# A change to a kernel

A Trainium2 kernel in Tile for eight cores. Each change is traced through the code before it is run; then its result is given, and at the end why.

## The reference

~~~python
import numpy as np
import jax
import jax.numpy as jnp
def _softmax(x, axis=-1):
    return jax.nn.softmax(x, axis=axis)
def _gelu(x):
    return jax.nn.gelu(x, approximate=True)
def _silu(x):
    return jax.nn.silu(x)
def _sigmoid(x):
    return jax.nn.sigmoid(x)
def _layernorm(x, axis=-1, eps=1e-05):
    m = jnp.mean(x, axis=axis, keepdims=True)
    v = jnp.var(x, axis=axis, keepdims=True)
    return (x - m) / jnp.sqrt(v + eps)
def _scatter_add(tgt, idx, src, axis=0):
    return tgt.at[idx].add(src)
def _segment_sum(src, seg, n):
    return jax.ops.segment_sum(src, seg, n)
kernel_name = 'mk_flamingo_gated_d1_seqx_r4_bcc993'
def setup_float32(seed: int=0):
    np.random.seed(seed)
    _w = jnp.asarray
    def _rec_inputs():
        import jax
        import jax.numpy as jnp
        _rk = jax.random.key(0)
        x = -0.000125 + 0.9999 * jax.random.normal(jax.random.fold_in(_rk, 1), (4, 512, 512), jnp.float32)
        _lenS = 512 - jax.random.randint(jax.random.fold_in(_rk, 7), (4,), 0, max(1, 512 // 4) + 1, jnp.int32)
        _lenS2 = 512 - jax.random.randint(jax.random.fold_in(_rk, 8), (4,), 0, max(1, 512 // 4) + 1, jnp.int32)
        fside_BxS2xS2_0 = -3.05549e-07 + 0.0199987 * jax.random.normal(jax.random.fold_in(_rk, 11), (4, 512, 512), jnp.float32)
        _ctx_1024P = jax.random.normal(jax.random.fold_in(_rk, 12), (4, 16, 256), jnp.float32)
        _ctx_1024c = jax.random.dirichlet(jax.random.fold_in(_rk, 512), 0.3 * jnp.ones((16,), jnp.float32), (4, 512))
        _ctx_1024t = jnp.einsum('bsk,bkd->bsd', _ctx_1024c, _ctx_1024P)
        _ctx_1024t = _ctx_1024t * jax.lax.rsqrt(jnp.mean(jnp.square(_ctx_1024t)) + 1e-12) * 0.953939
        ctx_1024 = 6.82029e-06 + 0.0200006 * (_ctx_1024t + 0.3 * jax.random.normal(jax.random.fold_in(_rk, 612), (4, 512, 256), jnp.float32))
        _g = jax.random.normal(jax.random.fold_in(_rk, 9001), (2, 1), jnp.float32)
        _g = jnp.sign(_g) * jnp.maximum(jnp.abs(_g), 1.0) + (_g == 0) * 1.0
        g_xattn = _g[0]
        g_ffn = _g[1]
        return (x, fside_BxS2xS2_0, ctx_1024, g_xattn, g_ffn)
    x, fside_BxS2xS2_0, ctx_1024, g_xattn, g_ffn = _rec_inputs()
    def _L0_xattn_setup():
        import jax, jax.numpy as jnp
        import numpy as np
        EPS = 1e-06
        QMAX = 127.0
        def _smooth_quant_linear(x, w):
            amax_x = jnp.max(jnp.abs(x), axis=0)
            amax_w = jnp.max(jnp.abs(w), axis=0)
            s = jnp.sqrt(jnp.maximum(amax_x, EPS) / jnp.maximum(amax_w, EPS))
            s = jnp.maximum(s, EPS)
            xs = x / s
            ws = w * s
            x_scale = jnp.maximum(jnp.max(jnp.abs(xs), axis=-1, keepdims=True), EPS) / QMAX
            w_scale = jnp.maximum(jnp.max(jnp.abs(ws), axis=-1, keepdims=True), EPS) / QMAX
            x_q = jnp.clip(jnp.round(xs / x_scale), -QMAX, QMAX)
            w_q = jnp.clip(jnp.round(ws / w_scale), -QMAX, QMAX)
            return x_q @ w_q.T * x_scale * w_scale.T
        def _expert_forward(xe, guw, dw):
            h = _smooth_quant_linear(xe, guw)
            gate, up = jnp.split(h, 2, axis=-1)
            a = jax.nn.silu(gate) * up
            return _smooth_quant_linear(a, dw)
        key = jax.random.key(0)
        k1, k2, k3 = jax.random.split(key, 3)
        E, T, D, I = (8, 512, 512, 256)
        x = jax.random.normal(k1, (E, T, D), dtype=jnp.float32)
        gate_up_weight = jax.random.normal(k2, (E, 2 * I, D), dtype=jnp.float32) * 0.02
        down_weight = jax.random.normal(k3, (E, D, I), dtype=jnp.float32) * 0.02
        return {'x': x, 'gate_up_weight': gate_up_weight, 'down_weight': down_weight}
    _L0_xattn_all = _L0_xattn_setup()
    _L0_xattn_in = {k: v for k, v in _L0_xattn_all.items() if k in ()}
    del _L0_xattn_all
    def _L0_ffn_setup():
        import jax, jax.numpy as jnp
        import numpy as np
        TOP_K = 2
        key = jax.random.key(0)
        ks = jax.random.split(key, 5)
        B, S, D, M, E = (4, 512, 512, 512, 8)
        x = jax.random.normal(ks[0], (B, S, D), dtype=jnp.float32)
        gate_kernel = jax.random.normal(ks[1], (D, E), dtype=jnp.float32) / np.sqrt(D)
        wi_0 = jax.random.normal(ks[2], (E, D, M), dtype=jnp.float32) / np.sqrt(D)
        wi_1 = jax.random.normal(ks[3], (E, D, M), dtype=jnp.float32) / np.sqrt(D)
        wo = jax.random.normal(ks[4], (E, M, D), dtype=jnp.float32) / np.sqrt(M)
        return {'x': x, 'gate_kernel': gate_kernel, 'wi_0': wi_0, 'wi_1': wi_1, 'wo': wo}
    _L0_ffn_all = _L0_ffn_setup()
    _L0_ffn_in = {k: v for k, v in _L0_ffn_all.items() if k in ('gate_kernel', 'wi_0', 'wi_1', 'wo')}
    del _L0_ffn_all
    return {'x': x, 'fside_BxS2xS2_0': fside_BxS2xS2_0, 'ctx_1024': ctx_1024, 'g_xattn': g_xattn, 'g_ffn': g_ffn, 'L0_ffn_gate_kernel': _L0_ffn_in['gate_kernel'], 'L0_ffn_wi_0': _L0_ffn_in['wi_0'], 'L0_ffn_wi_1': _L0_ffn_in['wi_1'], 'L0_ffn_wo': _L0_ffn_in['wo']}
def reference_float32(x, fside_BxS2xS2_0, ctx_1024, g_xattn, g_ffn, L0_ffn_gate_kernel, L0_ffn_wi_0, L0_ffn_wi_1, L0_ffn_wo):
    import jax
    import jax.numpy as jnp
    def _L0_xattn_ref(x, gate_up_weight, down_weight):
        import jax, jax.numpy as jnp
        import numpy as np
        EPS = 1e-06
        QMAX = 127.0
        def _smooth_quant_linear(x, w):
            amax_x = jnp.max(jnp.abs(x), axis=0)
            amax_w = jnp.max(jnp.abs(w), axis=0)
            s = jnp.sqrt(jnp.maximum(amax_x, EPS) / jnp.maximum(amax_w, EPS))
            s = jnp.maximum(s, EPS)
            xs = x / s
            ws = w * s
            x_scale = jnp.maximum(jnp.max(jnp.abs(xs), axis=-1, keepdims=True), EPS) / QMAX
            w_scale = jnp.maximum(jnp.max(jnp.abs(ws), axis=-1, keepdims=True), EPS) / QMAX
            x_q = jnp.clip(jnp.round(xs / x_scale), -QMAX, QMAX)
            w_q = jnp.clip(jnp.round(ws / w_scale), -QMAX, QMAX)
            return x_q @ w_q.T * x_scale * w_scale.T
        def _expert_forward(xe, guw, dw):
            h = _smooth_quant_linear(xe, guw)
            gate, up = jnp.split(h, 2, axis=-1)
            a = jax.nn.silu(gate) * up
            return _smooth_quant_linear(a, dw)
        return jax.vmap(_expert_forward)(x, gate_up_weight, down_weight)
    def _L0_ffn_ref(x, gate_kernel, wi_0, wi_1, wo):
        import jax, jax.numpy as jnp
        import numpy as np
        TOP_K = 2
        E = gate_kernel.shape[-1]
        gate_logits = jnp.einsum('bsd,de->bse', x, gate_kernel)
        top_k_weights, top_k_indices = jax.lax.top_k(gate_logits, TOP_K)
        top_k_weights = jax.nn.softmax(top_k_weights.astype(jnp.float32), axis=-1).astype(x.dtype)
        combine_w = jnp.sum(jax.nn.one_hot(top_k_indices, E, dtype=x.dtype) * top_k_weights[..., None], axis=-2)
        h0 = jnp.einsum('bsd,edm->bsem', x, wi_0)
        h1 = jnp.einsum('bsd,edm->bsem', x, wi_1)
        h = jax.nn.silu(h0) * h1 * combine_w[..., None]
        out = jnp.einsum('bsem,emd->bsd', h, wo)
        return out
    x = x + jnp.tanh(g_xattn[0]) * _L0_xattn_ref(_layernorm(x, axis=-1), fside_BxS2xS2_0, ctx_1024)
    x = x + jnp.tanh(g_ffn[0]) * _L0_ffn_ref(_layernorm(x, axis=-1), L0_ffn_gate_kernel, L0_ffn_wi_0, L0_ffn_wi_1, L0_ffn_wo)
    return x
_drawn_inputs = setup_float32
def setup_float32(seed=0):
    import zlib
    import numpy as np
    out = dict(_drawn_inputs(seed))
    spreads = {}
    factors = {}
    for name, (base, spread) in spreads.items():
        noise = np.random.default_rng([zlib.crc32(name.encode()), seed]).standard_normal(out[name].shape)
        drawn = base * np.exp(spread * noise) if base else spread * noise
        out[name] = jnp.asarray(drawn.astype(out[name].dtype))
    for name, factor in factors.items():
        out[name] = (out[name] * factor).astype(out[name].dtype)
    return out
def setup_inputs():
    return {k: jnp.asarray(v).astype(jnp.bfloat16) for k, v in setup_float32(0).items()}
def reference(**inputs):
    out = reference_float32(**{k: v.astype(jnp.float32) for k, v in inputs.items()})
    return jax.tree.map(lambda v: v.astype(jnp.bfloat16), out)
~~~

## The kernel

This version passes the check below. Lines that stand in the diff are not repeated here, as marked.

~~~python
import ml_dtypes
import numpy as np
import concourse.bass as bass
from concourse import mybir
from concourse.replica_groups import PhysicalAddress, get_dma_mask_from_physical, logical_to_physical_core_id
F32 = mybir.dt.float32
BF16 = mybir.dt.bfloat16
F16 = mybir.dt.float16
U32 = mybir.dt.uint32
ALU = mybir.AluOpType
AF = mybir.ActivationFunctionType
AX = mybir.AxisListType
EPS = 1e-6
# ... lines 14 to 28 stand in the diff
    nc = tc.nc
    out = outs[0]
    V, S, G, T = nc.vector, nc.scalar, nc.gpsimd, nc.tensor
    P = 128
    ident_np = np.eye(128, dtype=np.float32)
    upper_np = np.triu(np.ones((128, 128), dtype=np.float32), 1)
    iota_np = np.broadcast_to(np.arange(128, dtype=np.float32) - BIG, (128, 128))
    const_np = np.ascontiguousarray(np.concatenate([ident_np, upper_np, iota_np], axis=1).astype(ml_dtypes.bfloat16))
    const_dram = nc.inline_tensor(const_np, "consts")
    with (
        tc.sbuf_pool(name="w", bufs=1) as wp,
        tc.sbuf_pool(name="s", bufs=1) as sp,
        tc.sbuf_pool(name="t", bufs=2) as tp,
# ... lines 42 to 68 stand in the diff
        wload = []
# ... lines 70 to 75 stand in the diff
        phalf = sp.tile([P, 16], F32, name="phalf")
        G.memset(phalf[:, 0:8], 0.5)
        G.memset(phalf[:, 8:16], -0.5)
        magic_t = sp.tile([P, 2], F32, name="magic_t")
        G.memset(magic_t[:, 0:1], MAGIC)
        G.memset(magic_t[:, 1:2], -MAGIC)
# ... lines 82 to 117 stand in the diff
                    lo[:, 1, :].rearrange("p (k a) -> p k a", a=1).to_broadcast([P, nk, 128]),
# ... lines 119 to 271 stand in the diff
            st2 = small(12, "ln2_st")
            mv2 = sp.tile([P, 2, 2], F32, name="ln2_mv")
# ... lines 274 to 289 stand in the diff
                for c in range(4):
                    T.matmul(lg_ps[:, t, :], lhsT=xoT[:, t, c, :], rhs=gk_sb[:, c, :], start=(c == 0), stop=False)
                for c in range(4):
                    T.matmul(lg_ps[:, t, :], lhsT=dlT[:, t, c, :], rhs=gk_sb[:, c, :], start=False, stop=(c == 3))
                V.scalar_tensor_tensor(z[:, t, :], gneg[:], mv2[:, t, 0:1], lg_ps[:, t, :], op0=ALU.mult, op1=ALU.add)
                V.max(vmax[:, t, :], z[:, t, :])
                V.max_index(imax[:, t, :], vmax[:, t, :], z[:, t, :])
            ve2 = small(2, "ve2")
            V.tensor_scalar(ve2[:], mv2[:, :, 1], LN_EPS, None, op0=ALU.add)
            rstd2 = small(2, "rstd2")
            G.tensor_tensor(rstd2[:], ve2[:], phalf[:, 8:10], op=ALU.pow)
            nmr2 = small(2, "nmr2")
            V.scalar_tensor_tensor(nmr2[:], mv2[:, :, 0], -1.0, rstd2[:], op0=ALU.mult, op1=ALU.mult)
            xb = sp.tile([P, 2, 512], BF16, name="xb")
            for t in range(2):
                S.activation(xb[:, t, :], x1[:, t, :], AF.Identity, bias=nmr2[:, t:t + 1], scale=rstd2[:, t:t + 1])
            imf = sp.tile([P, 2, 2], F32, name="imf")
            V.tensor_copy(imf[:], imax[:, :, 0:2])
            oh = sp.tile([P, 2, 2, 8], F32, name="oh")
            for t in range(2):
                for k in range(2):
# ... lines 311 to 321 stand in the diff
            npen = sp.tile([P, 2, 8], F32, name="npen")
            V.tensor_scalar(npen[:], mask[:], BIG, -2.0 * BIG, op0=ALU.mult, op1=ALU.add)
            V.tensor_tensor(pos[:], npen[:], pos_ps[:], op=ALU.add)
            dv = small(2, "dv")
            V.tensor_tensor(dv[:], vmax[:, :, 1], vmax[:, :, 0], op=ALU.subtract)
            dr = small(2, "dr")
            V.tensor_tensor(dr[:], dv[:], rstd2[:], op=ALU.mult)
            th = small(2, "th")
            S.activation(th[:], dr[:], AF.Tanh, scale=0.5)
            cwt = sp.tile([P, 2, 2], F32, name="cwt")
            V.tensor_scalar(cwt[:, 0, :], th[:], -0.5, 0.5, op0=ALU.mult, op1=ALU.add)
            V.tensor_scalar(cwt[:, 1, :], th[:], 0.5, 0.5, op0=ALU.mult, op1=ALU.add)
            V.tensor_scalar(cwt[:], cwt[:], tg[:, 1:2], None, op0=ALU.mult)
            cw = sp.tile([P, 2, 8], F32, name="cw")
            for j in range(2):
                V.tensor_scalar(cw[:, j, :], oh[:, j, 0, :], cwt[:, 0, j:j + 1], None, op0=ALU.mult)
                V.scalar_tensor_tensor(cw[:, j, :], oh[:, j, 1, :], cwt[:, 1, j:j + 1], cw[:, j, :], op0=ALU.mult, op1=ALU.add)
            cmax = small(1, "cmax")
            V.tensor_reduce(cmax[:], cnt_ps[:], axis=AX.X, op=ALU.max)
            over = small(1, "over", U32)
            V.tensor_scalar(over[:], cmax[:], float(C), None, op0=ALU.is_gt)
        s1_pool.__exit__(None, None, None)
        cc_bufs = sp.tile([P, 2, 8, 512], BF16, name="every")
        y2 = [sp.tile([P, 512], BF16, name=f"y2_{k}") for k in range(2)]
        hhs, pTs = [], []
        with tc.psum_pool(name="ps2", bufs=1) as pp:
            for e in range(8):
                pe_ = tp.tile([P, 2, C], BF16, name="pe_", tag="pe_", bufs=3)
                for j in range(2):
                    V.tensor_scalar(pe_[:, j, :], iota_b[:, 0:C], pos[:, j, e:e + 1], None, op0=ALU.is_equal)
                xg_ps = pp.tile([P, 4, C], F32, name="xg_ps", tag="xg", bufs=2)
                for c in range(4):
                    for j in range(2):
                        T.matmul(xg_ps[:, c, :], lhsT=xb[:, j, c * 128:(c + 1) * 128], rhs=pe_[:, j, :], start=(j == 0), stop=(j == 1))
                xg = tp.tile([P, 4, C], BF16, name="xg", tag="xg", bufs=3)
                V.tensor_copy(xg[:], xg_ps[:])
                h0 = pp.tile([P, 4, C], F32, name="h0", tag="h0", bufs=2)
                for m in range(4):
                    for c in range(4):
                        T.matmul(h0[:, m, :], lhsT=wi0[e][:, c, m * 128:(m + 1) * 128], rhs=xg[:, c, :], start=(c == 0), stop=(c == 3))
                sg = tp.tile([P, 4, C], F32, name="sg2", tag="sg2", bufs=2)
                S.activation(sg[:], h0[:], AF.Silu)
                h1 = pp.tile([P, 4, C], F32, name="h1", tag="h1", bufs=2)
                for m in range(4):
                    for c in range(4):
                        T.matmul(h1[:, m, :], lhsT=wi1[e][:, c, m * 128:(m + 1) * 128], rhs=xg[:, c, :], start=(c == 0), stop=(c == 3))
                hh = sp.tile([P, 4, C], BF16, name=f"hh{e}")
                V.tensor_tensor(hh[:], sg[:], h1[:], op=ALU.mult)
                hhs.append(hh)
                pc_ = tp.tile([P, 2, C], BF16, name="pc_", tag="pc_", bufs=3)
                for j in range(2):
                    V.tensor_scalar(pc_[:, j, :], iota_b[:, 0:C], pos[:, j, e:e + 1], cw[:, j, e:e + 1], op0=ALU.is_equal, op1=ALU.mult)
                pT_ps = pp.tile([C, 256], BF16, name="pT_ps", tag="pT", bufs=1)
                for j in range(2):
                    T.transpose(pT_ps[:, j * 128:(j + 1) * 128], pc_[:, j, :], ident_b[:])
                pT = sp.tile([C, 256], BF16, name=f"pT{e}")
                S.copy(pT[:], pT_ps[:])
                pTs.append(pT)
        n_over = nc.values_load(over[0:1, 0:1], min_val=0, max_val=1)
        with tc.If(n_over > 0, preferred_fallthrough_block=False):
            with (
                tc.sbuf_pool(name="ov", bufs=1) as op_,
                tc.psum_pool(name="ps3", bufs=1) as pp,
                tc.For_i(0, 8) as e,
            ):
                wl = []
                for nm in ("wi0", "wi1", "wo"):
                    w_ = op_.tile([P, 4, 512], BF16, name="ov_" + nm)
                    nc.sync.dma_start(out=w_[:], in_=ins[keys[nm]][bass.ds(e, 1)].rearrange("a (c p) m -> p (a c) m", p=P))
                    wl.append(w_)
                psel = op_.tile([P, 2, 2], F32, name="psel")
                V.tensor_copy(psel[:, 0, :], pos[:, :, bass.ds(e, 1)].rearrange("p a b -> p (a b)"))
                V.tensor_copy(psel[:, 1, :], cw[:, :, bass.ds(e, 1)].rearrange("p a b -> p (a b)"))
                for base in (C, C + 128):
                    po = op_.tile([P, 2], F32, name=f"po{base}")
                    V.tensor_scalar(po[:], psel[:, 0, :], -float(base), None, op0=ALU.add)
                    pg = op_.tile([P, 2, 128], BF16, name=f"pg{base}")
                    pc = op_.tile([P, 2, 128], BF16, name=f"pc{base}")
                    for j in range(2):
                        V.tensor_scalar(pg[:, j, :], iota_f[:], po[:, j:j + 1], None, op0=ALU.is_equal)
                        V.tensor_scalar(pc[:, j, :], iota_f[:], po[:, j:j + 1], psel[:, 1, j:j + 1], op0=ALU.is_equal, op1=ALU.mult)
                    xg_ps = pp.tile([P, 4, 128], F32, name="oxg", tag="oxg", bufs=1)
                    for c in range(4):
                        for j in range(2):
                            T.matmul(xg_ps[:, c, :], lhsT=xb[:, j, c * 128:(c + 1) * 128], rhs=pg[:, j, :], start=(j == 0), stop=(j == 1))
                    xg = op_.tile([P, 4, 128], BF16, name=f"oxg{base}")
                    V.tensor_copy(xg[:], xg_ps[:])
                    hp = []
                    for i in range(2):
                        h_ = pp.tile([P, 4, 128], F32, name=f"oh{i}", tag=f"oh{i}", bufs=1)
                        for m in range(4):
                            for c in range(4):
                                T.matmul(h_[:, m, :], lhsT=wl[i][:, c, m * 128:(m + 1) * 128], rhs=xg[:, c, :], start=(c == 0), stop=(c == 3))
                        hp.append(h_)
                    sg = op_.tile([P, 4, 128], F32, name=f"osg{base}")
                    S.activation(sg[:], hp[0][:], AF.Silu)
                    hh = op_.tile([P, 4, 128], BF16, name=f"ohh{base}")
                    V.tensor_tensor(hh[:], sg[:], hp[1][:], op=ALU.mult)
                    yp = pp.tile([P, 512], F32, name="oyp", tag="oyp", bufs=1)
                    for m in range(4):
                        T.matmul(yp[:], lhsT=hh[:, m, :], rhs=wl[2][:, m, :], start=(m == 0), stop=(m == 3))
                    ys = op_.tile([P, 512], BF16, name=f"oys{base}")
                    S.copy(ys[:], yp[:])
                    pT_ps = pp.tile([P, 256], BF16, name="opT", tag="opT", bufs=1)
                    for j in range(2):
                        T.transpose(pT_ps[:, j * 128:(j + 1) * 128], pc[:, j, :], ident_b[:])
                    pT = op_.tile([P, 256], BF16, name=f"opT{base}")
                    S.copy(pT[:], pT_ps[:])
                    for j in range(2):
                        cb = pp.tile([P, 512], F32, name="ocb", tag="ocb", bufs=1)
                        T.matmul(cb[:], lhsT=pT[:, j * 128:(j + 1) * 128], rhs=ys[:], start=True, stop=True)
                        V.tensor_tensor(x1[:, j, :], cb[:], x1[:, j, :], op=ALU.add)
        ov = out.rearrange("b (h j p) (k d) -> k p (b h) j d", p=P, j=2, k=2)
        every = cc_bufs
        with (
            tc.psum_pool(name="ps4", bufs=1) as pp,
            tc.collective(replica_groups=[list(range(8))], shared_outs=[every[:]], sems=2) as cc,
        ):
            for k in range(2):
                comb = [pp.tile([P, 256], F32, name=f"comb{j}", tag=f"comb{j}", bufs=2) for j in range(2)]
                for e in range(8):
                    yp = pp.tile([C, 256], F32, name="yp", tag="yp", bufs=3)
                    for m in range(4):
                        T.matmul(yp[:], lhsT=hhs[e][:, m, :], rhs=wo[e][:, m, k * 256:(k + 1) * 256], start=(m == 0), stop=(m == 3))
                    ys = tp.tile([C, 256], BF16, name="ys", tag="ys", bufs=4)
                    if e % 2:
                        S.copy(ys[:], yp[:])
                    else:
                        V.tensor_copy(ys[:], yp[:])
                    for j in range(2):
                        T.matmul(comb[j][:], lhsT=pTs[e][:, j * 128:(j + 1) * 128], rhs=ys[:], start=(e == 0), stop=(e == 7))
                for j in range(2):
                    V.tensor_tensor(y2[k][:, j * 256:(j + 1) * 256], comb[j][:], x1[:, j, k * 256:(k + 1) * 256], op=ALU.add)
                for arm in tc.SwitchCoreId([mybir.EngineType.Pool, mybir.EngineType.SP], n=128):
                    rank = arm.logical % 8
                    base = arm.logical - rank
                    dst = PhysicalAddress.from_phys(logical_to_physical_core_id(base))
                    if rank:
                        m = get_dma_mask_from_physical(arm.pa.phys, dst.phys)
                        cc.remote_dma(every[:, k, rank, :], y2[k][:], remote_sem=cc.sems[k], pid=dst.pnc, routing_id=dst.rid, dma_engine_mask=m)
                    else:
                        tot = sum(get_dma_mask_from_physical(logical_to_physical_core_id(base + r), dst.phys).bit_count() for r in range(1, 8))
                        nc.sync.dma_start(out=ov[k, :, 0, :, :], in_=y2[k][:].rearrange("p (j d) -> p j d", j=2))
                        if k == 0:
                            cc.wait_entry_barrier(synchronizes=[every[:]])
                        cc.wait_inc(cc.sems[k], tot, acquire=[every[:, k, :, :]])
                        for r in range(1, 8):
                            nc.sync.dma_start(out=ov[k, :, r, :, :], in_=every[:, k, r, :].rearrange("p (j d) -> p j d", j=2))
~~~

## The check

Each version is built for the chip and then run in the instruction-level simulator with its race detector on. The run must end, and the outputs must be finite and agree with the reference within bounds. A version can fail by a data race, a semaphore race, a deadlock, NaN or inf, wrong values, a read of memory that it has not written, or a refusal by the build. The simulator fills memory that was never written with NaN and refuses most reads of bytes that still belong to an earlier tile. Tile gives a tile its slot at its first write; tiles of one tag take their slots in the order in which the code first writes them, while other ready work may be reordered; a deadlock over slots is found when the kernel is built.

## Change 1, to the kernel above

~~~diff
--- before.py
+++ after.py
@@ -14,15 +14,11 @@
 LN_EPS = 1e-5
 MAGIC = 1536.0
 C = 96
-EARLY = 12
+AHEAD = (2, 6, 8, 11)
 BIG = 256.0
 def input_shard_spec():
     ab = ("core_a", "core_b")
-    return {
-        "x": (ab, None, None),
-        "fside_BxS2xS2_0": (ab, None, None),
-        "ctx_1024": (ab, None, None),
-    }
+    return {k: (ab, "hbm", None) for k in ("x", "fside_BxS2xS2_0", "ctx_1024")}
 def phys_of(arm, r):
     return PhysicalAddress.from_phys(logical_to_physical_core_id(arm.logical - arm.logical % 8 + r))
 def kernel(tc, ins, outs):
@@ -42,27 +38,24 @@
     ):
         s1_pool = tc.sbuf_pool(name="s1", bufs=1)
         sq = s1_pool.__enter__()
-        half_act = nc.scalar.snap(nc.scalar.partition_id() % 2)
-        half = nc.sync.snap(nc.sync.partition_id() % 2)
+        nc.scalar.preload_act_table(AF.Silu)
         cst = sp.tile([P, 384], BF16, name="cst")
-        x_sb = sq.tile([P, 4, 512], BF16, name="x_sb")
-        fs_sb = sq.tile([P, 4, 512], BF16, name="fs_sb")
-        ctx_sb = sq.tile([P, 4, 256], BF16, name="ctx_sb")
         x_own = sq.tile([P, 2, 512], BF16, name="x_own")
+        fs_sb = sq.tile([P, 2, 512], BF16, name="fs_sb")
+        ctx_sb = sq.tile([P, 2, 256], BF16, name="ctx_sb")
         gk_sb = sp.tile([P, 4, 8], BF16, name="gk_sb")
         g_sb = sp.tile([P, 2], BF16, name="g_sb")
-        xv = ins["x"].rearrange("a t d -> (a t) d")
-        fv = ins["fside_BxS2xS2_0"].rearrange("a t d -> (a t) d")
-        nc.gpsimd.dma_start(out=cst[:], in_=const_dram[:, :])
+        xv = ins["x"].rearrange("a (j p) d -> p (a j) d", p=P)
         for k in range(2):
-            nc.sync.dma_start(out=x_sb[:, 2 * k:2 * k + 2, :], in_=xv[256 * k:256 * k + 256, :].rearrange("(j p) d -> p j d", p=P))
-        for k in range(2):
-            nc.sync.dma_start(out=fs_sb[:, 2 * k:2 * k + 2, :], in_=fv[256 * k:256 * k + 256, :].rearrange("(j p) d -> p j d", p=P))
+            nc.sync.dma_start(out=x_own[:, k, :], in_=xv[:, k, :])
+        nc.scalar.dma_start(out=cst[:], in_=const_dram[:, :])
+        nc.scalar.dma_start(out=fs_sb[:], in_=ins["fside_BxS2xS2_0"].rearrange("a (j p) d -> p (a j) d", p=P))
         nc.sync.dma_start(out=ctx_sb[:], in_=ins["ctx_1024"].rearrange("a (j p) d -> p (a j) d", p=P))
-        nc.sync.dma_start(out=x_own[:], in_=xv[bass.ds(half * 256, 256), :].rearrange("(j p) d -> p j d", p=P))
         nc.sync.dma_start(out=gk_sb[:], in_=ins["L0_ffn_gate_kernel"].rearrange("(c p) e -> p c e", p=P))
         nc.sync.dma_start(out=g_sb[:, 0:1], in_=ins["g_xattn"].rearrange("(a b) -> a b", a=1).to_broadcast([P, 1]))
         nc.sync.dma_start(out=g_sb[:, 1:2], in_=ins["g_ffn"].rearrange("(a b) -> a b", a=1).to_broadcast([P, 1]))
+        half_act = nc.scalar.snap(nc.scalar.partition_id() % 2)
+        half_dve = nc.vector.snap(nc.vector.partition_id() % 2)
         keys = {"wi0": "L0_ffn_wi_0", "wi1": "L0_ffn_wi_1", "wo": "L0_ffn_wo"}
         wts = {nm: [wp.tile([P, 4, 512], BF16, name=f"{nm}_{e}") for e in range(8)] for nm in keys}
         order = [(nm, e) for e in range(8) for nm in ("wi0", "wi1")] + [("wo", e) for e in range(8)]
@@ -70,6 +63,10 @@
         for nm, e in order:
             wload.append(nc.sync.dma_start(out=wts[nm][e][:], in_=ins[keys[nm]][e].rearrange("(c p) m -> p c m", p=P)))
         wi0, wi1, wo = wts["wi0"], wts["wi1"], wts["wo"]
+        def loads_after(inst, k):
+            end = AHEAD[k + 1] if k + 1 < len(AHEAD) else len(wload)
+            for w_ in wload[AHEAD[k]:end]:
+                tc.add_manual_dep(w_.ins, inst.ins.name, mybir.DependencyInfo(mybir.DependencyClass.Sync, mybir.DependencyReason.DATA), reason="the exchange goes first")
         ident_b = cst[:, 0:128]
         upper_b = cst[:, 128:256]
         iota_b = cst[:, 256:384]
@@ -82,36 +79,45 @@
         ones_b = sp.tile([P, P], BF16, name="ones_b")
         G.memset(ones_b[:], 1.0)
         ident_h = sp.tile([P, P], F16, name="ident_h")
-        G.tensor_copy(ident_h[:], ident_b)
         ident_f = sp.tile([P, P], F32, name="ident_f")
-        G.tensor_copy(ident_f[:], ident_b)
         iota_f = sp.tile([P, P], F32, name="iota_f")
-        G.tensor_copy(iota_f[:], iota_b)
         iota8 = sp.tile([P, 8], F32, name="iota8")
-        G.tensor_scalar(iota8[:], iota_b[:, 0:8], BIG, None, op0=ALU.add)
         tg = sp.tile([P, 2], F32, name="tg")
-        S.activation(tg[:], g_sb[:], AF.Tanh)
         def small(n, nm, dt=F32):
             return sp.tile([P, n], dt, name=nm)
-        with tc.psum_pool(name="ps1", bufs=1) as pp:
+        exr = sp.tile([P, 10], F32, name="exr")
+        amr = sp.tile([P, 2], F32, name="amr")
+        wbuf = sq.tile([P, 2, 1028], BF16, name="wbuf")
+        cbuf = sq.tile([P, 2, 1024], BF16, name="cbuf")
+        def send(cc, k, dst_of, src_of, count=16):
+            for arm in tc.SwitchCoreId([mybir.EngineType.Pool], n=128):
+                h = arm.logical % 2
+                dst = phys_of(arm, (arm.logical % 8) ^ 1)
+                m = get_dma_mask_from_physical(arm.pa.phys, dst.phys)
+                cc.remote_dma(dst_of(h), src_of(h), remote_sem=cc.sems[k], pid=dst.pnc, routing_id=dst.rid, dma_engine_mask=m)
+        with (
+            tc.psum_pool(name="ps1", bufs=1) as pp,
+            tc.collective(replica_groups=[list(range(8))], shared_outs=[exr[:], amr[:], wbuf[:], cbuf[:]], sems=4, stream="pair") as cc,
+        ):
+            def bank(shape, dt, nm, tag):
+                return pp.tile(shape, dt, name=nm, tag=tag, bufs=4 if tag == "a" else 3)
             def smooth(ax, rw, nk, nm):
-                ra = sp.tile([P, 2, nk], F32, name="ra_" + nm)
-                for h in range(2):
-                    V.tensor_tensor(ra[:, h, :], ax[:], rw[:], op=ALU.mult)
+                ra = small(nk, "ra_" + nm)
+                V.tensor_tensor(ra[:], ax, rw, op=ALU.mult)
                 si = sp.tile([P, 2, nk], F32, name="si_" + nm)
-                ex = phalf[:].rearrange("p (h k) -> p h k", h=2)[:, :, 0:nk]
-                G.tensor_tensor(si[:], ra[:], ex, op=ALU.pow)
+                G.tensor_tensor(si[:, 0, :], ra[:], phalf[:, 0:nk], op=ALU.pow)
                 V.tensor_scalar(si[:, 0, :], si[:, 0, :], EPS, None, op0=ALU.max)
-                V.tensor_scalar(si[:, 1, :], si[:, 1, :], 1.0 / EPS, None, op0=ALU.min)
+                V.reciprocal(si[:, 1, :], si[:, 0, :])
                 hi = sp.tile([P, 2, nk], BF16, name="hi_" + nm)
-                V.tensor_copy(hi[:], si[:])
                 lo = sp.tile([P, 2, nk], F32, name="lo_" + nm)
-                V.tensor_tensor(lo[:], si[:], hi[:], op=ALU.subtract)
                 dg = sq.tile([P, 2, 2, nk, 128], BF16, name="dg_" + nm)
                 for c in range(nk):
                     V.tensor_scalar(dg[:, 0, 0, c, :], ident_b, si[:, 0, c:c + 1], None, op0=ALU.mult)
+                    S.activation(dg[:, 1, 0, c, :], ident_b, AF.Copy, scale=si[:, 1, c:c + 1])
+                V.tensor_copy(hi[:], si[:])
+                V.tensor_tensor(lo[:], si[:], hi[:], op=ALU.subtract)
+                for c in range(nk):
                     V.tensor_scalar(dg[:, 0, 1, c, :], ident_b, lo[:, 0, c:c + 1], None, op0=ALU.mult)
-                    S.activation(dg[:, 1, 0, c, :], ident_b, AF.Copy, scale=si[:, 1, c:c + 1])
                 G.tensor_tensor(
                     dg[:, 1, 1, :, :],
                     ident_b.rearrange("p (a n) -> p a n", a=1).to_broadcast([P, nk, 128]),
@@ -119,153 +125,147 @@
                     op=ALU.mult,
                 )
                 return dg
-            def quant_pair(srcT, off, dg, which, nk, qT, sc, col, evac, nm):
+            def quant(srcT, off, nt, dg, which, nk, sc, dst, evac, nm):
                 n = nk * 128
-                big = nk == 4
-                y = pp.tile([P, 2, n], F32, name="y_" + nm, tag="big" if big else "one", bufs=2 if big else 3)
-                for t in range(2):
+                y = bank([P, nt, n], F32, "y_" + nm, "a")
+                for t in range(nt):
+                    o = off + t * 128
                     for c in range(nk):
                         for h in range(2):
-                            T.matmul(y[:, t, c * 128:(c + 1) * 128], lhsT=srcT[:, c, off + t * 128:off + t * 128 + 128],
+                            T.matmul(y[:, t, c * 128:(c + 1) * 128], lhsT=srcT[:, c, o:o + 128],
                                      rhs=dg[:, which, h, c, :], start=(h == 0), stop=(h == 1))
-                rm = small(2, "rm_" + nm)
+                rm = small(nt, "rm_" + nm)
                 V.tensor_reduce(rm[:], y[:], axis=AX.X, op=ALU.max, apply_absolute_value=True)
-                V.tensor_scalar(sc[:, col:col + 2], rm[:], EPS, 1.0 / 127.0, op0=ALU.max, op1=ALU.mult)
-                r = small(2, "r_" + nm)
-                V.reciprocal(r[:], sc[:, col:col + 2])
-                q = tp.tile([P, 2, n], F16, name="q_" + nm, tag="q", bufs=2)
-                pt = pp.tile([P, nk, 2, 128], F16, name="qt_" + nm, tag="one", bufs=3)
-                for t in range(2):
+                V.tensor_scalar(sc, rm[:], EPS, 1.0 / 127.0, op0=ALU.max, op1=ALU.mult)
+                r = small(nt, "r_" + nm)
+                V.reciprocal(r[:], sc)
+                q = tp.tile([P, nt, n], F16, name="q_" + nm, tag="q", bufs=3)
+                pt = bank([P, nk, nt, 128], F16, "qt_" + nm, "b")
+                for t in range(nt):
                     S.activation(q[:, t, :], y[:, t, :], AF.Identity, bias=magic_t[:, 0:1], scale=r[:, t:t + 1])
                     for c in range(nk):
                         T.transpose(pt[:, c, t, :], q[:, t, c * 128:(c + 1) * 128], ident_h[:])
-                dst = qT[:, :, off:off + 256].rearrange("p c (t n) -> p c t n", t=2)
                 if evac == "act":
-                    S.activation(dst, pt[:], AF.Identity, bias=magic_t[:, 1:2])
-                else:
-                    V.tensor_scalar(dst, pt[:], -MAGIC, 127.0, op0=ALU.add, op1=ALU.min)
-            def bcast_row(cols, nk, dst):
-                ps = pp.tile([P, nk * 128], F32, name="bc", tag="one", bufs=3)
-                for c in range(nk):
-                    T.matmul(ps[:, c * 128:(c + 1) * 128], lhsT=cols[:, c:c + 1].to_broadcast([P, P]), rhs=ident_f[:], start=True, stop=True)
-                S.copy(dst, ps[:])
-            st = small(24, "ln1_st")
-            mv = sp.tile([P, 4, 2], F32, name="ln1_mv")
-            ve = small(4, "ln1_ve")
-            rstd = small(4, "ln1_rstd")
-            nmr = small(4, "ln1_nmr")
-            for k in range(2):
-                for j in (2 * k, 2 * k + 1):
-                    V.bn_stats(st[:, j * 6:(j + 1) * 6], x_sb[:, j, :])
-                    V.bn_aggr(mv[:, j, :], st[:, j * 6:(j + 1) * 6])
-                sl = slice(2 * k, 2 * k + 2)
-                V.tensor_scalar(ve[:, sl], mv[:, sl, 1], LN_EPS, None, op0=ALU.add)
-                G.tensor_tensor(rstd[:, sl], ve[:, sl], phalf[:, 8:10], op=ALU.pow)
-                V.scalar_tensor_tensor(nmr[:, sl], mv[:, sl, 0], -1.0, rstd[:, sl], op0=ALU.mult, op1=ALU.mult)
-            xn = sq.tile([P, 4, 512], BF16, name="xn")
-            tx = pp.tile([P, 4, 512], BF16, name="tx", tag="big", bufs=2)
-            axp = sp.tile([P, 2, 4], F32, name="axp")
-            for k in range(2):
-                for j in (2 * k, 2 * k + 1):
-                    if k == 0:
-                        S.activation(xn[:, j, :], x_sb[:, j, :], AF.Identity, bias=nmr[:, j:j + 1], scale=rstd[:, j:j + 1])
-                    else:
-                        V.tensor_scalar(xn[:, j, :], x_sb[:, j, :], mv[:, j, 0:1], rstd[:, j:j + 1], op0=ALU.subtract, op1=ALU.mult)
-                    for c in range(4):
-                        T.transpose(tx[:, c, j * 128:(j + 1) * 128], xn[:, j, c * 128:(c + 1) * 128], ident_b)
-                V.tensor_reduce(axp[:, k, :], tx[:, :, k * 256:k * 256 + 256], axis=AX.X, op=ALU.max, apply_absolute_value=True)
-            tw = pp.tile([P, 4, 512], BF16, name="tw", tag="big", bufs=2)
-            for j in range(4):
+                    return S.activation(dst, pt[:], AF.Identity, bias=magic_t[:, 1:2])
+                return V.tensor_scalar(dst, pt[:], -MAGIC, 127.0, op0=ALU.add, op1=ALU.min)
+            st = small(12, "ln1_st")
+            mv = sp.tile([P, 2, 2], F32, name="ln1_mv")
+            ve = small(2, "ln1_ve")
+            rstd = small(2, "ln1_rstd")
+            for j in range(2):
+                V.bn_stats(st[:, j * 6:(j + 1) * 6], x_own[:, j, :])
+                V.bn_aggr(mv[:, j, :], st[:, j * 6:(j + 1) * 6])
+            V.tensor_scalar(ve[:], mv[:, :, 1], LN_EPS, None, op0=ALU.add)
+            G.tensor_tensor(rstd[:], ve[:], phalf[:, 8:10], op=ALU.pow)
+            xn = sq.tile([P, 2, 512], BF16, name="xn")
+            tx = bank([P, 4, 256], BF16, "tx", "a")
+            ex = small(10, "ex")
+            for j in range(2):
+                V.tensor_scalar(xn[:, j, :], x_own[:, j, :], mv[:, j, 0:1], rstd[:, j:j + 1], op0=ALU.subtract, op1=ALU.mult)
+                for c in range(4):
+                    T.transpose(tx[:, c, j * 128:(j + 1) * 128], xn[:, j, c * 128:(c + 1) * 128], ident_b)
+            tw = bank([P, 4, 256], BF16, "tw", "a")
+            for j in range(2):
                 for c in range(4):
                     T.transpose(tw[:, c, j * 128:(j + 1) * 128], fs_sb[:, j, c * 128:(c + 1) * 128], ident_b)
-            aw1 = small(4, "aw1")
-            V.tensor_reduce(aw1[:], tw[:], axis=AX.X, op=ALU.max, apply_absolute_value=True)
-            V.tensor_scalar(aw1[:], aw1[:], EPS, None, op0=ALU.max)
-            rw1 = small(4, "rw1")
-            V.reciprocal(rw1[:], aw1[:])
-            fsT = sq.tile([P, 4, 512], BF16, name="fsT")
-            for c in range(4):
-                S.copy(fsT[:, c, :], tw[:, c, :])
-            ax1 = small(4, "ax1")
-            V.scalar_tensor_tensor(ax1[:], axp[:, 0, :], EPS, axp[:, 1, :], op0=ALU.max, op1=ALU.max)
-            xnT = sq.tile([P, 4, 256], BF16, name="xnT")
-            S.copy(xnT[:], tx[:, :, bass.ds(half_act * 256, 256)])
-            dg1 = smooth(ax1, rw1, 4, "l1")
-            tcx = pp.tile([P, 2, 512], BF16, name="tcx", tag="one", bufs=3)
-            for j in range(4):
+            fsT = sq.tile([P, 4, 256], BF16, name="fsT")
+            S.copy(fsT[:], tw[:])
+            tcx = bank([P, 2, 256], BF16, "tcx", "a")
+            for j in range(2):
                 for c in range(2):
                     T.transpose(tcx[:, c, j * 128:(j + 1) * 128], ctx_sb[:, j, c * 128:(c + 1) * 128], ident_b)
-            ctxT = sq.tile([P, 2, 512], BF16, name="ctxT")
+            ctxT = sq.tile([P, 2, 256], BF16, name="ctxT")
             S.copy(ctxT[:], tcx[:])
+            V.tensor_reduce(ex[:, 4:8], tw[:], axis=AX.X, op=ALU.max, apply_absolute_value=True)
+            V.tensor_reduce(ex[:, 8:10], tcx[:], axis=AX.X, op=ALU.max, apply_absolute_value=True)
+            ex_i = V.tensor_reduce(ex[:, 0:4], tx[:], axis=AX.X, op=ALU.max, apply_absolute_value=True)
+            xnT = sq.tile([P, 4, 256], BF16, name="xnT")
+            S.copy(xnT[:], tx[:])
+            loads_after(ex_i, 0)
+            send(cc, 0, lambda h: exr[:], lambda h: ex[:])
+            cc.wait_inc(cc.sems[0], 16, acquire=[exr[:]])
+            G.tensor_copy(ident_h[:], ident_b)
+            G.tensor_copy(ident_f[:], ident_b)
+            G.tensor_copy(iota_f[:], iota_b)
+            G.tensor_scalar(iota8[:], iota_b[:, 0:8], BIG, None, op0=ALU.add)
+            S.activation(tg[:], g_sb[:], AF.Tanh)
+            mx = small(10, "mx")
+            V.scalar_tensor_tensor(mx[:], ex[:], EPS, exr[:], op0=ALU.max, op1=ALU.max)
+            rw = small(6, "rw")
+            V.reciprocal(rw[:], mx[:, 4:10])
+            dg1 = smooth(mx[:, 0:4], rw[:, 0:4], 4, "l1")
             xqT = sq.tile([P, 4, 256], BF16, name="xqT")
-            wqT = sq.tile([P, 4, 512], BF16, name="wqT")
             xsc = small(2, "xsc")
-            wsc = small(4, "wsc")
-            quant_pair(xnT, 0, dg1, 1, 4, xqT, xsc, 0, "dve", "x1")
-            quant_pair(fsT, 0, dg1, 0, 4, wqT, wsc, 0, "dve", "w1a")
+            wsc = small(2, "wsc")
+            wslot = wbuf[:, bass.ds(half_dve, 1), 0:1024].rearrange("p a (c t n) -> p (a c) t n", c=4, t=2)
+            for t in range(2):
+                wq_i = quant(fsT, t * 128, 1, dg1, 0, 4, wsc[:, t:t + 1], wslot[:, :, t:t + 1, :], "dve", f"w1_{t}")
+            V.tensor_copy(wbuf[:, bass.ds(half_dve, 1), 1024:1028].bitcast(F32).rearrange("p a n -> p (a n)"), wsc[:])
+            loads_after(wq_i, 1)
+            send(cc, 1, lambda h: wbuf[:, h, :], lambda h: wbuf[:, h, :])
+            cc.wait_inc(cc.sems[1], 16, acquire=[wbuf[:]])
+            for t in range(2):
+                quant(xnT, t * 128, 1, dg1, 1, 4, xsc[:, t:t + 1], xqT[:, :, t * 128:(t + 1) * 128].rearrange("p c (t n) -> p c t n", t=1), "dve", f"x1_{t}")
+            xr_ps = bank([P, 256], F32, "xr_ps", "b")
+            for t in range(2):
+                T.matmul(xr_ps[:, t * 128:(t + 1) * 128], lhsT=xsc[:, t:t + 1].to_broadcast([P, P]), rhs=ident_f[:], start=True, stop=True)
             xrow = sq.tile([P, 256], F32, name="xrow")
-            bcast_row(xsc, 2, xrow[:])
-            quant_pair(fsT, 256, dg1, 0, 4, wqT, wsc, 2, "dve", "w1b")
-            aw2 = small(2, "aw2")
-            V.tensor_reduce(aw2[:], ctxT[:], axis=AX.X, op=ALU.max, apply_absolute_value=True)
-            V.tensor_scalar(aw2[:], aw2[:], EPS, None, op0=ALU.max)
-            rw2 = small(2, "rw2")
-            V.reciprocal(rw2[:], aw2[:])
+            S.copy(xrow[:], xr_ps[:])
             hp = []
             for g in range(2):
-                ps = pp.tile([P, 2, 256], F32, name=f"mm1_{g}", tag="one", bufs=3)
+                ps = bank([P, 2, 256], F32, f"mm1_{g}", "a")
                 for i in range(2):
-                    o = (2 * g + i) * 128
                     for c in range(4):
-                        T.matmul(ps[:, i, :], lhsT=wqT[:, c, o:o + 128], rhs=xqT[:, c, :], start=(c == 0), stop=(c == 3))
+                        o = c * 256 + i * 128
+                        T.matmul(ps[:, i, :], lhsT=wbuf[:, g, o:o + 128], rhs=xqT[:, c, :], start=(c == 0), stop=(c == 3))
                 hp.append(ps)
             hg = sq.tile([P, 2, 256], F32, name="hg")
             sg = sq.tile([P, 2, 256], F32, name="sg")
             hu = sq.tile([P, 2, 256], F32, name="hu")
             aT = sq.tile([P, 2, 256], BF16, name="aT")
             am = small(2, "am")
+            ws = [wbuf[:, g, 1024:1028].bitcast(F32) for g in range(2)]
             for i in range(2):
-                V.scalar_tensor_tensor(hg[:, i, :], hp[0][:, i, :], wsc[:, i:i + 1], xrow[:], op0=ALU.mult, op1=ALU.mult)
+                V.scalar_tensor_tensor(hg[:, i, :], hp[0][:, i, :], ws[0][:, i:i + 1], xrow[:], op0=ALU.mult, op1=ALU.mult)
                 S.activation(sg[:, i, :], hg[:, i, :], AF.Silu)
             for i in range(2):
-                V.scalar_tensor_tensor(hu[:, i, :], hp[1][:, i, :], wsc[:, 2 + i:3 + i], xrow[:], op0=ALU.mult, op1=ALU.mult)
+                V.scalar_tensor_tensor(hu[:, i, :], hp[1][:, i, :], ws[1][:, i:i + 1], xrow[:], op0=ALU.mult, op1=ALU.mult)
             V.tensor_tensor(aT[:], hu[:], sg[:], op=ALU.mult)
             am_i = V.tensor_reduce(am[:], aT[:], axis=AX.X, op=ALU.max, apply_absolute_value=True)
-            for w_ in wload[EARLY:]:
-                tc.add_manual_dep(w_.ins, am_i.ins.name, mybir.DependencyInfo(mybir.DependencyClass.Sync, mybir.DependencyReason.DATA), reason="exchange first")
-            amr = small(2, "amr")
-            with tc.collective(replica_groups=[list(range(8))], shared_outs=[amr[:]], sems=1, stream="pair") as cc:
-                for arm in tc.SwitchCoreId([mybir.EngineType.Pool], n=128):
-                    dst = phys_of(arm, (arm.logical % 8) ^ 1)
-                    m = get_dma_mask_from_physical(arm.pa.phys, dst.phys)
-                    cc.remote_dma(amr[:], am[:], remote_sem=cc.sems[0], pid=dst.pnc, routing_id=dst.rid, dma_engine_mask=m)
-                cc.wait_inc(cc.sems[0], 16, acquire=[amr[:]])
+            loads_after(am_i, 2)
+            send(cc, 2, lambda h: amr[:], lambda h: am[:])
+            cc.wait_inc(cc.sems[2], 16, acquire=[amr[:]])
             lg_ps = pp.tile([P, 2, 8], F32, name="lg_ps", tag="lg", bufs=1)
-            txo = pp.tile([P, 2, 4, 128], BF16, name="txo", tag="one", bufs=3)
+            txo = bank([P, 2, 4, 128], BF16, "txo", "b")
             for t in range(2):
                 for c in range(4):
                     T.transpose(txo[:, t, c, :], x_own[:, t, c * 128:(c + 1) * 128], ident_b)
             xoT = sq.tile([P, 2, 4, 128], BF16, name="xoT")
             S.copy(xoT[:], txo[:])
-            gs_ps = pp.tile([P, 8], F32, name="gs_ps", tag="one", bufs=3)
+            gs_ps = bank([P, 8], F32, "gs_ps", "b")
             for c in range(4):
                 T.matmul(gs_ps[:], lhsT=ones_b[:], rhs=gk_sb[:, c, :], start=(c == 0), stop=(c == 3))
             gneg = small(8, "gneg")
             S.mul(gneg[:], gs_ps[:], -1.0)
             ax2 = small(2, "ax2")
             V.scalar_tensor_tensor(ax2[:], am[:], EPS, amr[:], op0=ALU.max, op1=ALU.max)
-            dg2 = smooth(ax2, rw2, 2, "l2")
+            dg2 = smooth(ax2[:], rw[:, 4:6], 2, "l2")
             aqT = sq.tile([P, 2, 256], BF16, name="aqT")
-            cqT = sq.tile([P, 2, 512], BF16, name="cqT")
             asc = small(2, "asc")
-            csc = small(4, "csc")
-            quant_pair(ctxT, 0, dg2, 0, 2, cqT, csc, 0, "dve", "w2a")
-            quant_pair(ctxT, 256, dg2, 0, 2, cqT, csc, 2, "act", "w2b")
-            quant_pair(aT, 0, dg2, 1, 2, aqT, asc, 0, "dve", "x2")
-            cscg = small(4, "cscg")
+            csc = small(2, "csc")
+            cscg = small(2, "cscg")
+            cslot = cbuf[:, bass.ds(half_dve, 1), 0:512].rearrange("p a (c t n) -> p (a c) t n", c=2, t=2)
+            cq_i = quant(ctxT, 0, 2, dg2, 0, 2, csc[:], cslot, "dve", "w2")
             V.tensor_scalar(cscg[:], csc[:], tg[:, 0:1], None, op0=ALU.mult)
-            crow = sq.tile([P, 512], F32, name="crow")
-            bcast_row(cscg, 4, crow[:])
+            cr_ps = bank([P, 256], F32, "cr_ps", "b")
+            for t in range(2):
+                T.matmul(cr_ps[:, t * 128:(t + 1) * 128], lhsT=cscg[:, t:t + 1].to_broadcast([P, P]), rhs=ident_f[:], start=True, stop=True)
+            S.copy(cbuf[:, bass.ds(half_act, 1), 512:1024].bitcast(F32).rearrange("p a n -> p (a n)"), cr_ps[:])
+            loads_after(cq_i, 3)
+            send(cc, 3, lambda h: cbuf[:, h, :], lambda h: cbuf[:, h, :])
+            cc.wait_inc(cc.sems[3], 16, acquire=[cbuf[:]])
+            quant(aT, 0, 2, dg2, 1, 2, asc[:], aqT[:].rearrange("p c (t n) -> p c t n", t=2), "dve", "x2")
+            crow = cbuf[:, :, 512:1024].bitcast(F32)
             x1 = sp.tile([P, 2, 512], F32, name="x1")
             dl = sq.tile([P, 2, 512], BF16, name="dl")
             dlT = sq.tile([P, 2, 4, 128], BF16, name="dlT")
@@ -274,16 +274,16 @@
             z = sp.tile([P, 2, 8], F32, name="z")
             vmax = sp.tile([P, 2, 8], F32, name="vmax")
             imax = sp.tile([P, 2, 8], U32, name="imax")
-            lgs = []
-            for t in range(2):
-                ps = pp.tile([P, 512], F32, name="mm2", tag="big", bufs=2)
-                for c in range(2):
-                    T.matmul(ps[:], lhsT=aqT[:, c, t * 128:(t + 1) * 128], rhs=cqT[:, c, :], start=(c == 0), stop=(c == 1))
-                V.scalar_tensor_tensor(dl[:, t, :], ps[:], asc[:, t:t + 1], crow[:], op0=ALU.mult, op1=ALU.mult)
+            for t in range(2):
+                ps = bank([P, 2, 256], F32, "mm2", "a")
+                for h in range(2):
+                    for c in range(2):
+                        T.matmul(ps[:, h, :], lhsT=aqT[:, c, t * 128:(t + 1) * 128], rhs=cbuf[:, h, c * 256:(c + 1) * 256], start=(c == 0), stop=(c == 1))
+                V.scalar_tensor_tensor(dl[:, t, :].rearrange("p (h n) -> p h n", h=2), ps[:], asc[:, t:t + 1], crow, op0=ALU.mult, op1=ALU.mult)
                 V.tensor_tensor(x1[:, t, :], dl[:, t, :], x_own[:, t, :], op=ALU.add)
                 V.bn_stats(st2[:, t * 6:(t + 1) * 6], x1[:, t, :])
                 V.bn_aggr(mv2[:, t, :], st2[:, t * 6:(t + 1) * 6])
-                tdl = pp.tile([P, 4, 128], BF16, name="tdl", tag="one", bufs=3)
+                tdl = bank([P, 4, 128], BF16, "tdl", "b")
                 for c in range(4):
                     T.transpose(tdl[:, c, :], dl[:, t, c * 128:(c + 1) * 128], ident_b)
                 S.copy(dlT[:, t, :, :], tdl[:])
@@ -311,11 +311,11 @@
                     V.tensor_scalar(oh[:, t, k, :], iota8[:], imf[:, t, k:k + 1], None, op0=ALU.is_equal)
             mask = sp.tile([P, 2, 8], BF16, name="mask")
             V.tensor_tensor(mask[:], oh[:, :, 0, :], oh[:, :, 1, :], op=ALU.add)
-            pos_ps = pp.tile([P, 2, 8], F32, name="pos_ps", tag="one", bufs=3)
+            pos_ps = pp.tile([P, 2, 8], F32, name="pos_ps", tag="b", bufs=3)
             T.matmul(pos_ps[:, 0, :], lhsT=upper_b, rhs=mask[:, 0, :], start=True, stop=True)
             T.matmul(pos_ps[:, 1, :], lhsT=ones_b[:], rhs=mask[:, 0, :], start=True, stop=False)
             T.matmul(pos_ps[:, 1, :], lhsT=upper_b, rhs=mask[:, 1, :], start=False, stop=True)
-            cnt_ps = pp.tile([P, 8], F32, name="cnt_ps", tag="one", bufs=3)
+            cnt_ps = pp.tile([P, 8], F32, name="cnt_ps", tag="b", bufs=3)
             T.matmul(cnt_ps[:], lhsT=ones_b[:], rhs=mask[:, 0, :], start=True, stop=False)
             T.matmul(cnt_ps[:], lhsT=ones_b[:], rhs=mask[:, 1, :], start=False, stop=True)
             pos = sp.tile([P, 2, 8], F32, name="pos")
~~~

### Trace

1. The diff, hunk by hunk.
 - Shard spec: the three activations are also split on "hbm" along their 512-row axis. `EARLY` becomes `AHEAD = (2, 6, 8, 11)`.
 - Loads: `x_sb` goes; `x_own`, `fs_sb` [P,2,512] and `ctx_sb` [P,2,256] hold half the rows. `cst` and `fs_sb` load on the ACT queue. `half` goes, `half_dve` comes.
 - `loads_after`: splits the manual deps over `wload` into four parts.
 - Collective "pair": four semaphores, shared `exr`, `amr`, `wbuf`, `cbuf`, now around the whole ps1 body. `bank` tags "a" (4) and "b" (3).
 - `smooth`: reciprocal instead of a second pow. `quant`: variable `nt` and an AP destination.
 - Body: exchanges of maxima, quantized w1 with scales, `am`, and quantized ctx with scale rows.
 - mm2: two column halves out of `cbuf`; `pos_ps` and `cnt_ps` take tag "b".

2. Shapes of the loads. The visible axes are four batches over `ab` and two halves over "hbm", so one core gets x [1,256,512]. `"a (j p) d -> p (a j) d"` with p=128 gives [128,2,512]; `xv[:, k, :]` for k=0,1 fills `x_own`. fs gives [128,2,512] and ctx [128,2,256]; all match. Does "hbm" index agree with `arm.logical % 2`? The output code uses rank r with `(b h)`, so h is r % 2, and the pair is `(arm.logical % 8) ^ 1`. The mapping of the axis name itself is not printed; nothing printed contradicts it. `half` has no remaining reader.

3. PSUM. Tags a, b and lg take 4+3+1 = 8 banks. Sizes: `tx`, `tw` 4·256·2 = 2048 B; `tcx` 1024; y with nt=1, n=512 in F32 2048; y with nt=2, n=256 2048; mm1 and mm2 2048; qt 1024; `txo` 2048; `xr_ps` and `cr_ps` 1024. Each is one bank.

4. Slots of tag a, in write order: tx, tw, tcx, y_w1_0, y_w1_1, y_x1_0, y_x1_1, mm1_0, mm1_1, y_w2, y_x2, mm2, mm2. The fifth, y_w1_1, needs a free slot: tx's readers are `ex_i` and `S.copy(xnT[:], tx[:])`, and neither needs y_w1_1. tw is read by `fsT` and the reduce. Ahead of mm1_0 and mm1_1, y_w1_0 and y_w1_1 are both read through their q before the send. Ahead of y_w2, y_x1_0 is consumed before mm1. Ahead of mm2 at t=0, mm1_0 is read by `hg`. No cycle. Tag b: qt_w1_0, qt_w1_1, qt_x1_0, qt_x1_1, xr_ps, txo, gs_ps, qt_w2, cr_ps, qt_x2, tdl, tdl, pos_ps, cnt_ps. Each third predecessor is evacuated by one V or S instruction with no later need; for example xr_ps, the third before qt_w2, is read by `xrow`. Closed.

5. Weight loads: can a load wait on something that waits on it? Indices 2–5 wait on `ex_i`, 6–7 on `wq_i`, 8–10 on `am_i`, 11–23 on `cq_i`. Those four need x, fs, ctx, cst and the peer's messages, never a wi or wo tile. The x, ctx, gk and g loads are written ahead of `wload` on sync, and fs is on another queue. No cycle. Coverage is 2..23 without a gap.

6. First exchange. `ex` columns 0:4, 4:8 and 8:10 are all written before `send(cc, 0, ...)`. The peer's copy lands in `exr`; `wait_inc(cc.sems[0], 16, acquire=[exr[:]])` precedes `mx`. Both cores send before waiting, so the waits are not mutual. The 16 equals the count in the earlier pair exchange between the same cores. Every exchange has its own semaphore, so different increments cannot meet one wait; the Trainium skill (DMA page) warns about DMAs in flight sharing a semaphore, and that does not occur here. The unused `count` parameter has no effect.

7. Pool order: `ident_h`, `ident_f`, `iota_f`, `iota8` are now written after wait 0. First readers: the F16 transpose in `quant` and `xr_ps`, both later. bf16 transposes use `ident_b` from `cst`. The pow for `rstd` needs only `phalf`. No read before a write.

8. `smooth`: ra = ax·rw, where rw = 1/max(w,EPS). `phalf[:, 0:nk]` is 0.5, for nk=4 or 2. si0 = sqrt, floored at EPS, and si1 is its reciprocal: the reference's s and 1/s. `hi` and `lo` follow and all four parts of `dg` are written before return.

9. `wbuf`: does an incoming write meet a local one? Core h=0 writes `wbuf[:, bass.ds(half_dve, 1), ...]`, slot 0 at bytes 0–2055; its peer sends slot 1 into slot 1, bytes 2056–4111. The core sends its own slot 0 to the peer's slot 0, which the peer does not write locally. Disjoint bytes on either core. Is the outgoing slot complete? It reads 1028 elements: 1024 codes from two `quant` calls (t=0,1) and four bf16 units holding two F32 scales, all traced before `send`. The matmuls and `ws` are traced after `wait_inc(... acquire=[wbuf[:]])`.

10. Layout: code for c,t,n sits at c·256+t·128+n. mm1 reads `o = c * 256 + i * 128`; i=1,c=3 gives 896:1024, the last codes. g=0 is global rows 0–255, the gate; g=1 the up part. `ws[g]` column i pairs with rows i·128. The fp32 view starts at byte 2048, and at 2056+2048 = 4104 in slot 1: both divisible by 4, so the SBUF page's alignment rule holds. Folding a size-1 dimension `(a c)` leaves steps 256 and 128.

11. `cbuf`: codes occupy 0:512 (c·256+t·128+n), the F32 row 512:1024 holds 256 values, at byte 1024 of a 2048-byte slot. mm2 reads `c*256:(c+1)*256` for h and writes `ps[:, h, :]`; `crow` [P,2,256] lines up with columns h·256+n. `cr_ps` yields cscg along columns on every partition. V writes codes, S writes the row with `half_act`; both overlap the sent slot, so both precede the send by dependency.

12. Accumulation flags: in mm2 h=0 finishes before h=1 starts, and the later `first_mm` clears bits, not data, per the PSUM page. `y` and mm1 behave likewise, with finished groups only.

13. Numerics: maxima over both halves equal the reference's axis-0 maxima, for x, fs, ctx and `am`. Rounding by MAGIC in F16 is unchanged. `xn` uses subtract and multiply by mv and rstd. `x_own` feeds the residual as before.

14. Reuse: `every` is created after `s1_pool.__exit__`, but in `sp`, which stays open, so it does not overlay `wbuf` or `cbuf`; the pool "ov", opened later, may. Incoming writes were acquired by waits 1 and 3, and outgoing reads belong to traced instructions whose tile release depends on all accessors. Remote writes into `every` come under the second collective's entry barrier. Nothing printed breaks this.

15. Legality: V reads at most one PSUM tensor per instruction (`crow` is SBUF). Pool touches no PSUM. Register-held outputs go to SBUF, in ranges 0..1. `preload_act_table` and `bitcast` over a register-offset slice are builder behaviour that the Trainium skill does not describe.

16. Weighing: no printed fault found. The riskiest new access is the peer's write into `wbuf` while V fills the same tile; it is closed by `wbuf[:, h, :]` against `bass.ds(half_dve, 1)` and by `wait_inc(cc.sems[1], 16, acquire=[wbuf[:]])`. Residual doubt lies in the builder's treatment of local writes into shared outputs. The forecast is a pass.

Verdict before the run: it passes the check (chance of passing: 73 in 100).

### Result

The version produced NaN or inf.

~~~text
concourse.bass_interp.WorkerFailure: Worker process crashed during simulation: 3 (exit code 1), 6 (exit code 1), 7 (exit code 1), 8 (exit code 1)
Worker 3 raised bass_rust.NonfiniteError: wbuf_188 has 1 nan elements, 0.0007599708171206226%
(The other workers' errors are in this exception's `raised`, and on stderr.)
~~~

## Trying a fix

Worker 3 reports one NaN in `wbuf_188`; its percentage is 1/131584, and 128·1028 = 131584, so one whole slot was read as BF16. The access of that shape is `send(cc, 1, ...)` on `wbuf[:, h, :]`. Elements 1024:1028 hold two F32 scales, written through `bitcast(F32)`. As BF16, each scale's low 16 bits become a separate element, and low bits with an all-ones exponent field read as NaN or inf though the scale is finite. Packing the scales into the BF16 tile set this off. `cbuf` packs 256 F32 row values into 512:1024 likewise. The other workers' texts are cut. A repair must send each payload in its own dtype. Separate F32 shared tiles keep the finiteness check meaningful; both messages of an exchange count on its semaphore, so the wait takes 32.

~~~diff
--- before.py
+++ after.py
@@ -88,6 +88,8 @@
         exr = sp.tile([P, 10], F32, name="exr")
         amr = sp.tile([P, 2], F32, name="amr")
-        wbuf = sq.tile([P, 2, 1028], BF16, name="wbuf")
-        cbuf = sq.tile([P, 2, 1024], BF16, name="cbuf")
+        wbuf = sq.tile([P, 2, 1024], BF16, name="wbuf")
+        wscb = sq.tile([P, 2, 2], F32, name="wscb")
+        cbuf = sq.tile([P, 2, 512], BF16, name="cbuf")
+        crb = sq.tile([P, 2, 256], F32, name="crb")
         def send(cc, k, dst_of, src_of, count=16):
             for arm in tc.SwitchCoreId([mybir.EngineType.Pool], n=128):
@@ -98,5 +100,5 @@
         with (
             tc.psum_pool(name="ps1", bufs=1) as pp,
-            tc.collective(replica_groups=[list(range(8))], shared_outs=[exr[:], amr[:], wbuf[:], cbuf[:]], sems=4, stream="pair") as cc,
+            tc.collective(replica_groups=[list(range(8))], shared_outs=[exr[:], amr[:], wbuf[:], wscb[:], cbuf[:], crb[:]], sems=4, stream="pair") as cc,
         ):
             def bank(shape, dt, nm, tag):
@@ -201,8 +203,9 @@
             for t in range(2):
                 wq_i = quant(fsT, t * 128, 1, dg1, 0, 4, wsc[:, t:t + 1], wslot[:, :, t:t + 1, :], "dve", f"w1_{t}")
-            V.tensor_copy(wbuf[:, bass.ds(half_dve, 1), 1024:1028].bitcast(F32).rearrange("p a n -> p (a n)"), wsc[:])
+            V.tensor_copy(wscb[:, bass.ds(half_dve, 1), :].rearrange("p a n -> p (a n)"), wsc[:])
             loads_after(wq_i, 1)
             send(cc, 1, lambda h: wbuf[:, h, :], lambda h: wbuf[:, h, :])
-            cc.wait_inc(cc.sems[1], 16, acquire=[wbuf[:]])
+            send(cc, 1, lambda h: wscb[:, h, :], lambda h: wscb[:, h, :])
+            cc.wait_inc(cc.sems[1], 32, acquire=[wbuf[:], wscb[:]])
             for t in range(2):
                 quant(xnT, t * 128, 1, dg1, 1, 4, xsc[:, t:t + 1], xqT[:, :, t * 128:(t + 1) * 128].rearrange("p c (t n) -> p c t n", t=1), "dve", f"x1_{t}")
@@ -225,5 +228,5 @@
             aT = sq.tile([P, 2, 256], BF16, name="aT")
             am = small(2, "am")
-            ws = [wbuf[:, g, 1024:1028].bitcast(F32) for g in range(2)]
+            ws = [wscb[:, g, :] for g in range(2)]
             for i in range(2):
                 V.scalar_tensor_tensor(hg[:, i, :], hp[0][:, i, :], ws[0][:, i:i + 1], xrow[:], op0=ALU.mult, op1=ALU.mult)
@@ -261,10 +264,11 @@
             for t in range(2):
                 T.matmul(cr_ps[:, t * 128:(t + 1) * 128], lhsT=cscg[:, t:t + 1].to_broadcast([P, P]), rhs=ident_f[:], start=True, stop=True)
-            S.copy(cbuf[:, bass.ds(half_act, 1), 512:1024].bitcast(F32).rearrange("p a n -> p (a n)"), cr_ps[:])
+            S.copy(crb[:, bass.ds(half_act, 1), :].rearrange("p a n -> p (a n)"), cr_ps[:])
             loads_after(cq_i, 3)
             send(cc, 3, lambda h: cbuf[:, h, :], lambda h: cbuf[:, h, :])
-            cc.wait_inc(cc.sems[3], 16, acquire=[cbuf[:]])
+            send(cc, 3, lambda h: crb[:, h, :], lambda h: crb[:, h, :])
+            cc.wait_inc(cc.sems[3], 32, acquire=[cbuf[:], crb[:]])
             quant(aT, 0, 2, dg2, 1, 2, asc[:], aqT[:].rearrange("p c (t n) -> p c t n", t=2), "dve", "x2")
-            crow = cbuf[:, :, 512:1024].bitcast(F32)
+            crow = crb[:]
             x1 = sp.tile([P, 2, 512], F32, name="x1")
             dl = sq.tile([P, 2, 512], BF16, name="dl")
~~~

Every exchanged byte is now read in the dtype in which it was written, so no half of an F32 number can look like NaN. The slots stay disjoint per core and the payload totals are the same, so space hardly moves. The new risk is the count: two messages of 16 on one semaphore, with both tiles acquired at 32. A race or a wrong value later in the kernel could have been hidden by the early stop; that doubt is moderate. Chance of passing: 77 in 100.

The patched version passed the check.

The run confirms that sending the F32 values in F32 tiles ends the stop, and that both waits take 32; it was not run on a chip. The patch quiets the check: the program moves and reads the same values as before. It gives up the single message for exchanges 1 and 3, each now two sends. No run tested the `crb` hunks alone, so they are not proven necessary. The words "A repair must send each payload in its own dtype" were too strict: a send of the packed slot through a view in which every element is finite would also answer this stop. The forecast's doubt about a hidden race or wrong value did not come true.

## Why change 1 failed

The rule is that the simulator judges finiteness by the type under which it sees the bytes, while a transfer between equal types casts nothing. The old bytes were not wrong: the peer took the scales back as F32 through `ws`. With 256 low halves in a slot and about 1 chance in 256 each, about one bad pattern is expected. Before the change no F32 value stood in a BF16 tile; `am` went out as F32 into `amr`.

On a chip nothing would be harmed: only the checker objects.

The trace in hindsight. Step 10 went wrong. It took "The fp32 view starts at byte 2048" and tested only alignment and layout, assuming that F32 bits inside a BF16 tile are neutral. The printed lines were enough to see the risk: the scale copy bitcasts to F32, and `send(cc, 1, ...)` passes `wbuf[:, h, :]` with no bitcast. Step 9 counted the same "four bf16 units holding two F32 scales" and asked only whether they were written. Step 11 passed the F32 row in `cbuf` the same way; that fault could come later, if a low half there has the NaN pattern, and the patched version removes it too. Step 15 put `bitcast` down to builder behaviour and step 16 placed the residual doubt in local writes to shared outputs; neither touched the type of the transfer. Step 6 spoke of waits as if they blocked; here `cc.wait_inc` orders later accesses of the acquired buffers. Its conclusion stands.

To carry over. When a change packs F32 values into a BF16 buffer by `bitcast` and then sends those bytes, check which type the transfer sees: random mantissa halves can read as NaN or inf there. Give the F32 values an F32 tile of their own, or a view in which every element is finite.
